# A change to a kernel

A Trainium2 kernel in raw Bass. Each change is traced through the code before it is run; then its result is given, and at the end why.

## The inputs

From the reference program:

~~~python
kernel_name = 'mk_xattn_ffn_d2_seqx_r8_96eee0'
~~~

The reference program's inputs, by name, type and shape:

~~~text
x: float32 [8, 256, 128]
ctx_1024: float32 [8, 256, 128]
itok_BxS_8_8191: int32 [8, 256]
itok_BxS2_1_8191: int32 [8, 256]
mask_BxSxS2_if1: int32 [8, 256, 256]
L0_xattn_wq_w: float32 [128, 128]
L0_xattn_wq_b: float32 [128]
L0_xattn_wk_w: float32 [128, 128]
L0_xattn_wk_b: float32 [128]
L0_xattn_wv_w: float32 [128, 128]
L0_xattn_wv_b: float32 [128]
L0_xattn_wo_w: float32 [128, 128]
L0_xattn_wo_b: float32 [128]
L0_ffn_Wg: float32 [128, 8]
L0_ffn_bg: float32 [8]
L0_ffn_W1: float32 [8, 128, 512]
L0_ffn_b1: float32 [8, 512]
L0_ffn_W2: float32 [8, 512, 128]
L0_ffn_b2: float32 [8, 128]
L1_xattn_W_q: float32 [128, 128]
L1_xattn_W_k: float32 [128, 128]
L1_xattn_W_v: float32 [128, 128]
L1_xattn_W_o: float32 [128, 128]
L1_ffn_W_fc: float32 [512, 128]
L1_ffn_W_proj: float32 [128, 512]
~~~

## The kernel

This version passes the check below. Parts that the changes do not touch are left out, as marked.

~~~python
from contextlib import ExitStack
import numpy as np
import concourse.bass as bass
from concourse import mybir
F32 = mybir.dt.float32
F16 = mybir.dt.float16
BF16 = mybir.dt.bfloat16
I32 = mybir.dt.int32
U32 = mybir.dt.uint32
ALU = mybir.AluOpType
ACT = mybir.ActivationFunctionType
AX = mybir.AxisListType
P = 128
B, S, D, H = 8, 256, 128, 16
DH = D // H
QT = S // P
NT = B * QT
HG = 4
NG = H // HG
NE, HID = 8, 512
# ... lines 21 to 24 left out
W_CHUNK = W_BLOCKS // B
# ... lines 26 to 36 left out
def constants():
    eye = np.eye(P, dtype=np.float32)
    before = np.triu(np.ones((P, P), np.float32), 1)
# ... lines 40 to 45 left out
    slope_col = np.tile(slopes.astype(np.float32), B)[:, None]
# ... lines 47 to 55 left out
def layer(index, sem):
    names = ["ctx_loaded", "norm_own", "xvar", "xrstd", "xn_ready", "xnT_done", "xnT_copied",
             "q_done", "q_copied", "k_done", "k_copied", "v_done", "v_copied", "q_hi", "q_lo",
# ... lines 59 to 61 left out
    ly = {n: sem(f"L{index}_{n}") for n in names}
    ly.update(index=index, bias=index == 0, position=index == 1)
    if ly["position"]:
# ... lines 65 to 69 left out
def build(nc, t, out):
    with ExitStack() as ctx:
        def sb(name, shape, dt=F32):
            return ctx.enter_context(nc.sbuf_tensor(name, shape, dt))
        def psum(name, shape, dt=F32):
            return ctx.enter_context(nc.psum_tensor(name, shape, dt))
        def sem(name):
            return ctx.enter_context(nc.semaphore(name))
        X = sb("X", [P, NT + QT, D])
        eye = sb("eye", [P, P])
        eye16 = sb("eye16", [P, P], F16)
        rows = sb("rows", [P, 3])
        W = {}
        for L in range(2):
            for n in "qkvo":
                W[n, L] = sb(f"w{n}{L}", [P, D])
        qkb = sb("qkb", [P, 3])
        qkbs = sb("qkbs", [P, 2])
        vb = sb("vb", [P, D])
        ob = sb("ob", [P, D])
        ctxT = [sb(f"ctxT{i}", [P, S]) for i in range(2)]
        xn = [sb(f"xn{i}", [P, QT, D]) for i in range(2)]
# ... lines 92 to 100 left out
        qf, kf = sb("qf", [P, S]), sb("kf", [P, S])
        q_hi = [sb(f"q_hi{i}", [P, S], F16) for i in range(2)]
        q_lo = [sb(f"q_lo{i}", [P, S], F16) for i in range(2)]
# ... lines 104 to 112 left out
        Pt = [sb(f"Pt{i}", [P, HG, QT * S]) for i in range(NG)]
# ... lines 114 to 116 left out
        attn = sb("attn", [P, QT, D])
# ... lines 118 to 131 left out
        mask_least = sb("mask_least", [P, 1])
        mask_hit = sb("mask_hit", [P, 1])
        mask_any = sb("mask_any", [P, 1], I32)
        mk = {n: sem(f"mask_{n}") for n in ("raw", "bias", "own", "count", "any")}
        layers = ly = [layer(0, sem), layer(1, sem)]
        loaded, loaded_x, loaded_late, pos_stored = sem("loaded"), sem("loaded_x"), sem("loaded_late"), sem("pos_stored")
        inited, zeroed = sem("inited"), sem("zeroed")
        N_LOADS, N_LOADS_X, N_LATE = 6, 4, 21
        N_PARTS_MADE = 8
        INIT_KEYS, INIT_TILES, INIT_SECOND, N_INIT = 15, 18, 23, 26
        pos_dram = nc.dram_tensor("pos_parts_dram", (B, H, KS, S), F16).ap()
        parts_made = sem("parts_made")
        w_ff = sb("w_ff", [P, W_BLOCKS, P])
        b1c = sb("b1c", [P, HC, NE])
        braw = sb("braw", [P, NE * D // P])
        brest = sb("brest", [P, NE * D // P])
        bparts = sb("bparts", [P, PARTS, NE * D // P], F16)
        b2rows = sb("b2rows", [P, NE * D], F16)
        ones16 = sb("ones16", [P, P], F16)
        wg = sb("wg", [P, NE])
        bg = sb("bg", [P, NE])
        xn2 = Pt[2][:, :, :].rearrange("p i (t d) -> p (i t) d", d=D)
        before = sb("before", [P, P])
# ... lines 155 to 158 left out
        onehot = sb("onehot", [P, NT, NE])
# ... lines 160 to 162 left out
        gate = sb("gate", [P, NT])
# ... lines 164 to 184 left out
        xn_dram = nc.dram_tensor("normed_x", (NT * P, D), F32).ap()
        ys_dram = nc.dram_tensor("sorted_y", (SLOT_TILES * P, D), F32).ap()
        gT = [sb(f"gT{i}", [P, S]) for i in range(2)]
        st_all = sb("st_all", [P, NT, 6])
        mv_all = sb("mv_all", [P, NT, 2])
        ve_all = sb("ve_all", [P, NT])
        rstd_all = sb("rstd_all", [P, NT])
        xt = [sb(f"xt{i}", [P, D]) for i in range(XT_BUFS)]
        x_t = [sb(f"x_t{i}", [P, P]) for i in range(X_BUFS)]
        w1_t = [sb(f"w1_t{i}", [P, HC, P]) for i in range(X_BUFS)]
        hf = [sb(f"hf{i}", [P, HID]) for i in range(HF_BUFS)]
        ysb = [sb(f"ysb{i}", [P, D]) for i in range(Y_BUFS)]
        yg = Pt[3][:, :, :].rearrange("p i (t d) -> p (i t) d", d=D)
# ... lines 198 to 204 stand in the diff
        wpr = sb("wpr", [P, HC, D])
        hr, h2 = ([Pt[n][:, 2 * i:2 * i + 2, :].rearrange("p a (k n) -> p (a k) n", k=QT) for i in range(2)]
                  for n in range(2))
        mem = [Pt[2 + i][:, :, :].rearrange("p i (k n) -> p (i k) n", n=S) for i in range(2)]
        spike = [sb(f"spike{i}", [P, STEPS, S], F16) for i in range(2)]
# ... lines 210 to 212 left out
        fin = [sb(f"fin{i}", [P, QT, D]) for i in range(2)]
        ff = {n: sem(f"ff_{n}") for n in ("norm_own", "var", "rstd", "xn", "xT", "xTc", "h", "relu", "sq", "y",
                                          "yc", "mem", "above", "spike", "count", "out", "stored0", "stored1")}
        block = ctx.enter_context(nc.Block())
        def slots_loop(eng, slot_fn):
            for s in range(-3, B + 1):
# ... lines 219 to 221 left out
        def exists(s, d):
            return s is None or 0 <= s + d < B
        def attention_on_tensor(pe, ly, masked, ffn=None):
# ... lines 225 to 241 left out
            def scores(b, i, nxt, cur):
                for hh in range(2):
                    h = 2 * i + hh
                    if nxt:
                        if h == 0:
                            pe.wait_ge(ly["q_tile"], 64 * (b + 2))
                            pe.wait_ge(ly["k_rep"], 48 * (b + 2))
                            if ly["position"]:
# ... lines 250 to 252 left out
                    if cur and hh == 0:
# ... lines 254 to 257 left out
                    for n in range(QT):
                        if nxt:
                            first = p1(b + 1, h, n)
                        if cur:
# ... lines 262 to 264 left out
                if cur:
                    second.then_inc(ly["p2_done"], 1)
            def pv(b, par, g):
# ... lines 268 to 270 left out
                for k in range(QT):
                    for i in range(HG):
                        mm = pe.matmul(M[O_BANK[g]][32 * i:32 * i + 32, 0:S], Vt[par][:, k, HG * g + i, :],
                                       Pt[g][:, i, k * S:(k + 1) * S], start=(k == 0), stop=(k == QT - 1))
# ... lines 275 to 281 left out
            def slot_fn(b, par, s):
                new, nxt, cur, old, older = (exists(s, d) for d in (2, 1, 0, -1, -2))
                par1 = 1 - par
                if s == -1 and ly["bias"]:
                    pe.wait_ge(loaded_x, 16 * N_LOADS_X)
                    pe.matmul(M[1][:, 0:D], vb[:, :], W["o", 0][:, :], start=True, stop=True).then_inc(ly["vb_turned"], 1)
                def pair(i):
                    scores(b, i, nxt, cur)
# ... lines 290 to 299 left out
                gate = s == B and ly["bias"]
                pair(0)
                if ffn and s == B:
                    pe.wait_ge(ly["exp_done"], 8 * B - 1)
# ... lines 304 to 307 left out
                if cur:
# ... lines 309 to 315 left out
                if new:
                    pe.wait_ge(ly["xn_ready"], b + 3)
                    if cur:
                        pe.wait_ge(ly["mT_copied"], 2 * b + 2)
                    elif nxt:
# ... lines 321 to 323 left out
                    for q in range(QT):
                        mm = pe.transpose(M[0][:, q * P:(q + 1) * P], xn[par][:, q, :], eye[:, :])
                    mm.then_inc(ly["xnT_done"], 1)
                if gate:
# ... lines 328 to 336 left out
                if gate:
# ... lines 338 to 397 left out
        def keys_on_scalar(act, ly, b, nxt):
# ... lines 399 to 407 left out
            if b == -2:
                act.wait_ge(ly["k_hi"], 1)
                if ly["bias"]:
                    act.wait_ge(inited, INIT_TILES)
                for block in (0, 2):
                    act.dma_start(Kt[0][block:P:4, :, :], k_hi[:, :]).then_inc(ly["k_rep"], 16)
        def attention_on_scalar(act, ly, ffn=None):
            def o_copy(b, par, g):
                act.wait_ge(ly["pv_done"], 4 * b + g + 1)
                act.activation(Osb[par][:, g, :], M[O_BANK[g]][:, 0:S], ACT.Identity,
                               bias=rows[:, 2:3] if ly["position"] else 0.0).then_inc(ly["o_copied"], 1)
            def slot_fn(b, par, s):
                new, nxt, cur, old, older = (exists(s, d) for d in (2, 1, 0, -1, -2))
                def exp(i):
# ... lines 422 to 435 left out
                exp(0)
                if old:
                    o_copy(b - 1, 1 - par, 3)
                if ffn and s == B:
                    ffn_start(ffn, -2)
                if cur:
                    m_copy(b, 1)
                exp(1)
# ... lines 444 to 448 left out
                exp(2)
                if new:
                    act.wait_ge(ly["q_done"], b + 3)
                    if nxt:
                        act.wait_ge(ly["q_lo"], b + 2)
                    act.activation(qf[:, :], M[0][:, 0:S], ACT.Identity, bias=qkbs[:, 0:1] if ly["bias"] else 0.0,
                                   scale=QK / float(np.sqrt(DH))).then_inc(ly["q_copied"], 1)
                    act.wait_ge(ly["q_copied"], b + 3)
                    if cur:
                        act.wait_ge(ly["q_tile"], 64 * (b + 1))
                    act.activation(q_hi[par][:, :], qf[:, :], ACT.Copy).then_inc(ly["q_hi"], 1)
                    if s == -2:
                        act.wait_ge(ly["q_hi"], 1)
                        for block in range(2):
                            act.dma_start(Qt[0][block:P:4, :, :], q_hi[par][:, :]).then_inc(ly["q_tile"], 16)
                exp(3)
                gate = s == B and ly["bias"]
                if gate:
# ... lines 467 to 472 left out
                if gate:
# ... lines 474 to 476 left out
                if nxt and ly["bias"]:
                    m_copy(b + 1, 0)
                exp(4)
                if ffn and s == B - 1:
                    ffn_start(ffn, -3)
                if nxt and ly["position"]:
                    m_copy(b + 1, 0)
                if cur:
# ... lines 485 to 487 left out
                exp(5)
                exp(6)
                if cur:
                    o_copy(b, par, 1)
                exp(7)
                if cur:
# ... lines 494 to 497 left out
        def norm_stats(v, b, own, var, applied=None):
            norm_sums(v, b, own)
            norm_moments(v, b, own, var, applied)
        def norm_sums(v, b, own):
            for q in range(QT):
                i = v.bn_stats(st6[:, q, :], X[:, b * QT + q, :])
            i.then_inc(own, 1)
        def norm_moments(v, b, own, var, applied):
            v.wait_ge(own, 2 * b + 1)
            carrier_on_vector(v)
            if applied:
                v.wait_ge(*applied)
            for q in range(QT):
                i = v.bn_aggr(mv[:, q, :], st6[:, q, :])
            i.then_inc(own, 1)
            v.wait_ge(own, 2 * b + 2)
            v.tensor_scalar(ve[:, :], mv[:, :, 1], EPS, None, ALU.add).then_inc(var, 1)
        def norm_apply(v, b, dst, rst, done):
            v.wait_ge(rst, b + 1)
            for q in range(QT):
                i = v.tensor_scalar(dst[:, q, :], X[:, b * QT + q, :], mv[:, q, 0:1], rstd[:, q:q + 1],
                                    ALU.subtract, ALU.mult)
            i.then_inc(done, 1)
        def norm_apply_on_gpsimd(pool, ly, b, nxt, par):
            pool.wait_ge(ly["xrstd"], b + 1)
            if nxt:
                pool.wait_ge(ly["xnT_done"], b - 1)
            for q in range(QT):
                i = pool.tensor_scalar(xn[par][:, q, :], X[:, b * QT + q, :], mv[:, q, 0:1], rstd[:, q:q + 1],
                                       ALU.subtract, ALU.mult)
            i.then_inc(ly["xn_ready"], 1)
        def norm_root(pool, b, var, rst):
            pool.wait_ge(var, b + 1)
            pool.tensor_tensor(rstd[:, :], ve[:, :], mhalf[:, 0:QT], ALU.pow).then_inc(rst, 1)
        def first_tiles_on_vector(v):
            v.tensor_scalar(Kt[0][:, :, :], Kt[0][:, :, :], rows[:, 0:1], None, ALU.add).then_inc(inited, 1)
            v.tensor_scalar(q_const[:, :, :], q_const[:, :, :], rows[0:KB, 1:2], None, ALU.add).then_inc(inited, 1)
        def other_tiles_on_vector(v):
            v.tensor_copy(eye16[:, :], eye[:, :]).then_inc(inited, 1)
            v.tensor_copy(eye_bf[:, :], eye[:, :]).then_inc(inited, 1)
            for i in range(1, NBUF):
                v.memset(Kt[i][:, :, :], 0.0).then_inc(inited, 1)
            v.memset(Vt[1][:, :, :, :], 0.0).then_inc(inited, 1)
            v.wait_ge(inited, INIT_SECOND)
            v.memset(Vt[1][:, :, :, DH], 1.0).then_inc(inited, 1)
            for i in range(1, NBUF):
                v.tensor_scalar(Kt[i][:, :, :], Kt[i][:, :, :], rows[:, 0:1], None, ALU.add).then_inc(inited, 1)
        def attention_on_vector(v, ly, ffn=None):
            def reduce(b, par, h):
# ... lines 547 to 549 left out
                v.tensor_reduce(nm[par][:, h // 8, :, h % HG, h // HG % 2], S1[h % 2][:, :, :], AX.X, ALU.max, negate=True)\
                 .then_inc(ly["max_done"], 1)
            def shift(b, par, half):
# ... lines 553 to 555 left out
                v.tensor_scalar(mparts[par][:, half, :, :, 0, :].rearrange("p q i g -> p (q i) g"),
                                nm[par][:, half, :, :, :].rearrange("p q i g -> p (q i) g"), 1.0 / MROW, None, ALU.mult) \
                 .then_inc(ly["m_parts"], 1)
            def o_norm(b, q):
# ... lines 560 to 564 left out
                    v.wait_ge(ly["aT_done"], b)
                v.tensor_tensor(attn[:, q, :].rearrange("p (h d) -> p h d", d=DH), ot[:, :, 0:DH],
                                rc[:, q, :].unsqueeze(2).to_broadcast([P, H, DH]), ALU.mult).then_inc(ly["ot_norm"], 1)
            def applied(b):
                if b:
                    return ly["xn_ready"], b
                return (layers[0]["xn_ready"], B) if ly["position"] else None
            def slot_fn(b, par, s):
                nxt, cur, old = (exists(s, d) for d in (1, 0, -1))
                ahead = s is None or s <= 5
                def r(i):
                    if nxt:
                        reduce(b + 1, 1 - par, 2 * i)
                        reduce(b + 1, 1 - par, 2 * i + 1)
                if cur and ly["bias"]:
                    shift(b, par, 1)
# ... lines 581 to 593 stand in the diff
                if s == -1 and ly["bias"]:
                    v.wait_ge(ly["vb_turned"], 1)
                    v.tensor_tensor(ob[:, :], ob[:, :], M[1][:, 0:D], ALU.add).then_inc(ly["ob_made"], 1)
                r(1)
                if s == B and ly["bias"]:
                    v.wait_ge(ly["pv_done"], NG * B - 1)
# ... lines 600 to 603 left out
                if s == -2 and ly["bias"]:
                    other_tiles_on_vector(v)
                if old:
                    o_norm(b - 1, 1)
                r(3)
                if nxt and ly["bias"]:
                    shift(b + 1, 1 - par, 0)
# ... lines 611 to 620 stand in the diff
                    gate_stats(v, 0, GATE_AHEAD * QT)
                    gate_variances(v, 0, GATE_AHEAD * QT)
                r(5)
                if nxt:
                    v.wait_ge(ly["v_done"], b + 2)
                    if old:
# ... lines 627 to 629 left out
                if ffn and s == B - 1:
                    ffn_start(ffn, -2)
                r(6)
                if old:
                    v.wait_ge(ly["op_done"], b)
                    if ly["bias"]:
                        v.wait_ge(ly["x_biased"], b)
                    x = X[:, (b - 1) * QT:b * QT, :].rearrange("p q d -> p (q d)")
                    v.tensor_tensor(x, M[1][:, 0:S], x, ALU.add).then_inc(ly["x_added"], 1)
                r(7)
            slots_loop(v, slot_fn)
        def key_rests_on_gpsimd(pool, ly, b, nxt):
# ... lines 642 to 644 left out
            pool.tensor_tensor(k_lo[:, :], kf[:, :], k_hi[:, :], ALU.subtract).then_inc(ly["k_lo"], 1)
        def attention_on_gpsimd(pool, ly):
            def parts(b, par, half):
# ... lines 648 to 654 left out
                pool.tensor_scalar(rest, own, 1.0 / MROW, 0.0, ALU.mult, ALU.add).then_inc(ly["own"], 1)
                pool.wait_ge(ly["own"], base + 1)
                pool.tensor_copy(part[0], rest).then_inc(ly["own"], 1)
                pool.wait_ge(ly["own"], base + 2)
                pool.tensor_tensor(rest, rest, part[0], ALU.subtract).then_inc(ly["own"], 1)
                pool.wait_ge(ly["own"], base + 3)
                pool.tensor_copy(part[1], rest).then_inc(ly["own"], 1)
                pool.wait_ge(ly["own"], base + 4)
# ... lines 663 to 692 stand in the diff
                if nxt and ly["bias"]:
                    pool.wait_ge(ly["ob_made"], 1)
                    pool.tensor_tensor(X[:, (b + 1) * QT:(b + 2) * QT, :], X[:, (b + 1) * QT:(b + 2) * QT, :],
# ... lines 696 to 701 stand in the diff
                    biases_on_gpsimd(pool)
                if s == 4 and ly["bias"]:
                    positions_on_gpsimd(pool)
            slots_loop(pool, slot_and_small_parts)
        def load_weights(sp, n):
            sp.dma_start(w_ff[:, W_CHUNK * n:W_CHUNK * n + W_CHUNK, :], t["w"][:, W_CHUNK * n:W_CHUNK * n + W_CHUNK, :]) \
# ... lines 708 to 710 left out
        def keys_on_sync(sp, ly, b, nxt):
# ... lines 712 to 722 left out
            if ly["position"]:
# ... lines 724 to 729 left out
        def attention_on_sync(sp, ly, late):
# ... lines 731 to 735 left out
            def slot_fn(b, par, s):
                new, nxt, cur = (exists(s, d) for d in (2, 1, 0))
                if new and cur:
                    sp.wait_ge(ly["v_done"], b + 1)
                    sp.wait_ge(ly["k_done"], b + 1)
                if s == -1 and ly["bias"]:
                    sp.wait_ge(inited, N_INIT)
                if new and not keys_ahead(ly, s):
                    context_on_sync(sp, ly, b, par)
                if cur:
                    rows_of_maximum(b, 1)
                    if ly["bias"]:
                        load_weights(sp, b)
                if new:
# ... lines 750 to 755 left out
                    if s > -2:
                        sp.wait_ge(ly["q_hi"], b + 3)
                        for block in range(2):
                            sp.dma_start(tile[block:P:4, :, :], q_hi[par][:, :]).then_inc(ly["q_tile"], 16)
                    sp.wait_ge(ly["q_lo"], b + 3)
                    sp.dma_start(tile[2:P:4, :, :], q_lo[par][:, :]).then_inc(ly["q_tile"], 16)
                    if not keys_ahead(ly, s):
                        keys_on_sync(sp, ly, b, nxt)
                if nxt:
                    rows_of_maximum(b + 1, 0)
                if s in (-1, 0, 1):
                    for dst, src in late[s + 1::3]:
# ... lines 768 to 773 stand in the diff
                ii = v.bn_stats(st_all[:, i, :], X[:, i, :])
            ii.then_inc(moe["norm_own"], 1)
        def gate_variances(v, start, end):
            n = 2 if start else 0
            v.wait_ge(moe["norm_own"], n + 1)
            for i in range(start, end):
                ii = v.bn_aggr(mv_all[:, i, :], st_all[:, i, :])
            ii.then_inc(moe["norm_own"], 1)
            v.wait_ge(moe["norm_own"], n + 2)
            v.tensor_scalar(ve_all[:, start:end], mv_all[:, start:end, 1], EPS, None, ALU.add).then_inc(moe["var"], 1)
        def gate_norms(v, start, end):
            v.wait_ge(moe["rstd"], 2 if start else 1)
            for b in range(start, end):
                for i in range(b * QT, b * QT + QT):
                    ii = v.tensor_scalar(xn2[:, i, :], X[:, i, :], mv_all[:, i, 0:1], rstd_all[:, i:i + 1],
                                         ALU.subtract, ALU.mult)
                ii.then_inc(moe["xn"], 1)
        def gate_on_vector(v):
            gate_stats(v, GATE_AHEAD * QT, NT)
            gate_variances(v, GATE_AHEAD * QT, NT)
            gate_norms(v, GATE_AHEAD, B)
            v.wait_ge(loaded_late, 16 * N_LATE)
            v.wait_ge(moe["gm"], B)
            v.tensor_tensor(logit[:, :, :], S1[0][:, 0, 0:NT * NE].rearrange("p (t e) -> p t e", e=NE),
                            bg[:, :].unsqueeze(1).to_broadcast([P, NT, NE]), ALU.add).then_inc(moe["logit"], 1)
# ... lines 799 to 804 left out
        def gate_products(pe, start, end):
            if start == 0:
                pe.wait_ge(loaded_late, 16 * N_LATE)
                pe.wait_ge(ly[0]["max_done"], H * B)
            for b in range(start, end):
                if b < B:
                    pe.wait_ge(moe["xn"], b + 1)
# ... lines 812 to 824 left out
        def gate_on_tensor(pe):
            gate_products(pe, GATE_AHEAD, B + 1)
            pe.wait_ge(moe["onehot"], 1)
            oh = onehot[:, :, :].rearrange("p t e -> p (t e)")
            pe.matmul(M[0][:, 0:P], before[:, :], oh, start=True, stop=True).then_inc(moe["ranks"], 1)
            pe.matmul(M[1][:, 0:P], ones32[:, :], oh, start=True, stop=True).then_inc(moe["ranks"], 1)
# ... lines 831 to 836 left out
        def gate_copies(act, start, end):
            for b in range(start, end):
# ... lines 839 to 843 left out
        def gate_on_scalar(act):
            gate_copies(act, GATE_AHEAD, B)
            act.wait_ge(moe["r"], 5)
            act.activation(t2[:, :, :].rearrange("p t e -> p (t e)"), t1[:, :, :].rearrange("p t e -> p (t e)"),
                           ACT.Exp).then_inc(moe["exp"], 1)
        def route_on_vector(v):
# ... lines 850 to 857 left out
            step(v.tensor_reduce(top[:, :], logit[:, :, :], AX.X, ALU.max))
            step(v.tensor_tensor(t1[:, :, :], logit[:, :, :], top[:, :].unsqueeze(2).to_broadcast(te), ALU.is_equal))
            step(v.tensor_tensor(t2[:, :, :], t1[:, :, :], num, ALU.mult))
            step(v.tensor_reduce(first[:, :], t2[:, :, :], AX.X, ALU.min))
            v.tensor_tensor(onehot[:, :, :], num, first[:, :].unsqueeze(2).to_broadcast(te), ALU.is_equal).then_inc(moe["onehot"], 1)
            step(v.tensor_tensor(t1[:, :, :], logit[:, :, :], top[:, :].unsqueeze(2).to_broadcast(te), ALU.subtract))
            v.wait_ge(moe["ranks"], 2)
            step(v.tensor_copy(tot[:, :, :], M[1][:, 0:P].rearrange("p (t e) -> p e t", e=NE)))
            step(v.tensor_tensor_scan(cum[:, :, :].rearrange("p e t -> p (e t)"), route_c[:, 1, :],
                                      tot[:, :, :].rearrange("p e t -> p (e t)"), 0.0, ALU.mult, ALU.add))
            step(v.tensor_scalar(cnt_i[:, :], cum[:, :, NT - 1], float(P - 1), None, ALU.add))
            step(v.tensor_scalar(cnt_s[:, :], cnt_i[:, :], 7, None, ALU.arith_shift_right))
            step(v.tensor_copy(ntile[:, :], cnt_s[:, :]))
            step(v.tensor_tensor_scan(tend[:, :], ones32[:, 0:NE], ntile[:, :], 0.0, ALU.mult, ALU.add))
            step(v.tensor_tensor(tstart[:, :], tend[:, :], ntile[:, :], ALU.subtract))
            step(v.tensor_tensor(rbase[:, :, :], cum[:, :, :], tot[:, :, :], ALU.subtract))
            step(v.scalar_tensor_tensor(rbase[:, :, :], tstart[:, :].unsqueeze(2).to_broadcast([P, NE, NT]), float(P),
                                        rbase[:, :, :], ALU.mult, ALU.add))
            step(v.tensor_tensor(cum[:, :, :], M[0][:, 0:P].rearrange("p (t e) -> p e t", e=NE), rbase[:, :, :], ALU.add))
            step(v.tensor_tensor(cum[:, :, :], cum[:, :, :], onehot[:, :, :].rearrange("p t e -> p e t"), ALU.mult))
            step(v.tensor_reduce(slotf[:, :], cum[:, :, :].rearrange("p e t -> p t e"), AX.X, ALU.add))
            v.tensor_copy(slot[:, :], slotf[:, :]).then_inc(moe["slots"], 1)
            v.wait_ge(moe["slots"], 1)
            step(v.tensor_scalar(tile_i[:, :], slot[:, :], 7, None, ALU.arith_shift_right))
            step(v.tensor_copy(tile_of[:, :], tile_i[:, :]))
            step(v.scalar_tensor_tensor(within[:, :], tile_of[:, :], -float(P), slotf[:, :], ALU.mult, ALU.add))
            ij = [P, NT, SLOT_TILES]
            step(v.tensor_tensor(is_tile_of[:, :, :], tile_of[:, :].unsqueeze(2).to_broadcast(ij),
                                 route_c[:, 2, 0:SLOT_TILES].unsqueeze(1).to_broadcast(ij), ALU.is_equal))
            v.tensor_tensor(token_at[:, :, :], is_tile_of[:, :, :], route_c[:, 3, 0:NT].unsqueeze(2).to_broadcast(ij),
                            ALU.mult).then_inc(moe["tokens_known"], 1)
# ... lines 889 to 895 left out
            step(v.tensor_tensor(cmp[:, :, :], tend[:, :].unsqueeze(1).to_broadcast(je),
                                 route_c[:, 2, 0:SLOT_TILES].unsqueeze(2).to_broadcast(je), ALU.is_le))
            step(v.tensor_reduce(expf[:, :], cmp[:, :, :], AX.X, ALU.add))
            v.tensor_scalar(expert[:, :], expf[:, :], float(NE - 1), None, ALU.min).then_inc(moe["slots"], 1)
            v.wait_ge(moe["exp"], 1)
            step(v.tensor_reduce(gsum[:, :], t2[:, :, :], AX.X, ALU.add))
            v.reciprocal(gate[:, :], gsum[:, :]).then_inc(moe["gate"], 1)
        def biases_on_gpsimd(pool):
            pool.wait_ge(loaded_late, 16 * N_LATE)
            pool.memset(b2rows[:, :], 0.0).then_inc(moe["bsplit"], 1)
            pool.tensor_scalar(brest[:, :], braw[:, :], WS, 0.0, ALU.mult, ALU.add).then_inc(moe["bsplit"], 1)
# ... lines 907 to 909 left out
            pool.tensor_tensor(brest[:, :], brest[:, :], bparts[:, 0, :], ALU.subtract).then_inc(parts_made, 1)
# ... lines 911 to 913 left out
            pool.tensor_tensor(bparts[:, 2, :], brest[:, :], bparts[:, 1, :], ALU.subtract).then_inc(moe["bsplit"], 1)
        def positions_on_gpsimd(pool):
            pool.tensor_copy(pos_f[:, :], pos_i[:, :]).then_inc(parts_made, 1)
            pool.wait_ge(parts_made, 3)
            pool.tensor_scalar(pos_r[:, :], pos_f[:, :], slope[:, 0:1], SC / MROW, ALU.mult, ALU.mult).then_inc(parts_made, 1)
# ... lines 919 to 921 left out
            pool.tensor_tensor(pos_r[:, :], pos_r[:, :], pos_parts[:, PARTS, :], ALU.subtract).then_inc(parts_made, 1)
# ... lines 923 to 925 left out
            pool.tensor_tensor(pos_parts[:, PARTS + 2, :], pos_r[:, :], pos_parts[:, PARTS + 1, :], ALU.subtract).then_inc(parts_made, 1)
        def mask_raw(n):
            return Pt[n][:, :, :].rearrange("p i n -> p (i n)").bitcast(I32)
# ... lines 929 to 934 left out
        def mask_on_vector(v, i):
            if i:
                v.wait_ge(mk["bias"], i)
                v.tensor_reduce(mask_min[:, i - 1:i], mask_bias[:, i - 1, :], AX.X, ALU.min).then_inc(mk["own"], 1)
            if i % 2 == 0:
                v.wait_ge(mk["raw"], 16 * (i // 2 + 1))
            v.tensor_scalar(mask_bias[:, i, :], mask_raw(i // 8)[:, i % 8 * S:i % 8 * S + S], 0.0, MASKED,
                            ALU.is_equal, ALU.mult).then_inc(mk["bias"], 1)
        def mask_count_on_vector(v):
            v.wait_ge(mk["bias"], NT)
            v.tensor_reduce(mask_min[:, NT - 1:NT], mask_bias[:, NT - 1, :], AX.X, ALU.min).then_inc(mk["own"], 1)
            v.wait_ge(mk["own"], NT)
            v.tensor_reduce(mask_least[:, :], mask_min[:, :], AX.X, ALU.min).then_inc(mk["own"], 1)
# ... lines 948 to 951 left out
        def mask_on_tensor(pe):
            pe.wait_ge(mk["own"], NT + 2)
            pe.wait_ge(moe["hf"], SLOT_TILES)
            pe.matmul(S2[0][:, 0, 0, 0:1], ones32[:, :], mask_hit[:, :], start=True, stop=True).then_inc(mk["count"], 1)
        def inputs_on_gpsimd(pool, start, end):
            for j in range(start, end):
                if j >= XT_BUFS:
                    pool.wait_ge(moe["tT"], j - XT_BUFS + 1)
                pool.indirect_dma_start(xt[j % XT_BUFS][:, :], None, xn_dram,
                                        bass.IndirectOffsetOnAxis(ap=source[:, j:j + 1].bitcast(U32), axis=0)) \
                    .then_inc(moe["xt"][j % XT_BUFS], 16)
        def gather(pool, start, end):
# ... lines 964 to 970 stand in the diff
            inputs_on_gpsimd(pool, 0, XT_BUFS)
            key_rests_on_gpsimd(pool, ly[1], -2, False)
            inputs_on_gpsimd(pool, XT_BUFS, SLOT_TILES)
# ... lines 974 to 980 stand in the diff
            for s in range(-3, SLOT_TILES + 2):
                slot_fn(s)
        def reused(b):
            return not isinstance(b, int) or b >= 2
        def normed_on_sync(sp, start, end):
            sp.wait_ge(moe["xn"], end)
            rows_out = xn_dram.rearrange("(i p) d -> p i d", p=P)
            sp.dma_start(rows_out[:, start * QT:end * QT, :], xn2[:, start * QT:end * QT, :]).then_inc(moe["xn_stored"], 16)
        def experts_on_sync(sp):
            context_on_sync(sp, ly[1], -2, 0)
            def store(j):
                sp.wait_ge(moe["ysb"], j + 1)
                sp.dma_start(ys_dram.rearrange("(j p) d -> j p d", p=P)[j, :, :], ysb[j % Y_BUFS][:, :]) \
# ... lines 994 to 1001 left out
        def experts_on_tensor(pe):
            pe.wait_ge(moe["slots"], 2)
            pe.wait_ge(moe["weights"], 16 * B)
            pe.wait_ge(moe["brows"], 16 * PARTS)
            first_keys_on_tensor(pe, ly[1])
            def second_weights(e, c):
                w = w_ff[:, NE * HC:, :].rearrange("p (e c) n -> p e (c n)", e=NE)
                return w[:, bass.ds(e, 1), c * P:(c + 1) * P].rearrange("p e n -> p (e n)")
            def experts_of(j, n):
                _, values = nc.values_load_multi_w_load_instructions(
                    expert[0:1, j:j + n], engines=[mybir.EngineType.PE], min_val=0, max_val=NE - 1,
                    skip_runtime_bounds_check_because="a tile's expert is a count of experts, clamped to the last")
                return values
            def first(j):
                pe.wait_ge(moe["w1"], j + 1)
                pe.wait_ge(moe["xc"], j + 1)
                if j >= H_BUFS:
                    pe.wait_ge(moe["hf"], j - H_BUFS + 1)
# ... lines 1020 to 1023 left out
            def turn(j):
# ... lines 1025 to 1027 left out
                if j >= 2:
                    pe.wait_ge(moe["xc"], j - 1)
                pe.transpose(M[j % 2][:, 0:P], xt[j % XT_BUFS][:, :], eye[:, :]).then_inc(moe["tT"], 1)
            def second(j, e):
                pe.wait_ge(moe["hf"], j + 1)
                if j >= 2:
                    pe.wait_ge(moe["ysb"], j - 1)
                o = S1[j % 2][:, 0, 0:D]
                for c in range(HC):
                    pe.matmul(o, hf[j % HF_BUFS][:, c * P:(c + 1) * P], second_weights(e, c), start=(c == 0), stop=False)
                pe.matmul(o, ones16[:, :], b2rows[:, bass.ds(e * D, D)], start=False, stop=True).then_inc(moe["y"], 1)
# ... lines 1039 to 1050 left out
        def experts_on_scalar(act):
            keys_on_scalar(act, ly[1], -2, False)
            act.wait_ge(moe["slots"], 2)
            for j in range(SLOT_TILES):
# ... lines 1055 to 1058 left out
                for c in range(HC):
                    i = act.activation(hf[j % HF_BUFS][:, c * P:(c + 1) * P],
                                       S2[j % H_BUFS // 2][:, j % 2, c // 2, (c % 2) * P:(c % 2 + 1) * P],
                                       ACT.Silu, bias=b1c[:, c, bass.ds(e, 1)])
                i.then_inc(moe["hf"], 1)
        def experts_on_vector(v):
            def w1_of(e):
                w = w_ff[:, 0:NE * HC, :].rearrange("p (e c) n -> p e (c n)", e=NE)
                return w[:, bass.ds(e, 1), :].rearrange("p e n -> p (e n)")
            v.wait_ge(moe["slots"], 2)
            v.wait_ge(moe["weights"], 16 * B)
            def slot_fn(s):
                if is_tile(s + 3):
# ... lines 1072 to 1075 left out
                    v.tensor_copy(w1_t[j % X_BUFS][:, :, :].rearrange("p c n -> p (c n)"),
                                  w1_of(e)).then_inc(moe["w1"], 1)
                    v.wait_ge(moe["tT"], j + 1)
                    v.tensor_copy(x_t[j % X_BUFS][:, :], M[j % 2][:, 0:P]).then_inc(moe["xc"], 1)
                if is_tile(s - 1):
                    j = s - 1
                    v.wait_ge(moe["y"], j + 1)
                    if j >= Y_BUFS:
                        v.wait_ge(moe["stored"][j % Y_BUFS], 16 * (j // Y_BUFS))
                    v.tensor_copy(ysb[j % Y_BUFS][:, :], S1[j % 2][:, 0, 0:D]).then_inc(moe["ysb"], 1)
                if 0 <= s - 3 < NT:
                    mask_on_vector(v, s - 3)
# ... lines 1088 to 1100 stand in the diff
            for s in range(-1, 2):
                slot_fn(s, s % 2, s)
            with eng.Fori(1, 2) as i:
                for par in range(2):
                    slot_fn(2 * i + par, par, None)
            for s in range(4, 10):
                slot_fn(s, s % 2, s)
        def ffn_on_vector(v):
            def apply(b, par):
                if reused(b):
                    v.wait_ge(ff["xT"], b - 1)
                norm_apply(v, b, xn[par], ff["rstd"], ff["xn"])
            def membrane(b, par, new):
# ... lines 1114 to 1117 left out
                for k in range(1, STEPS):
                    if k > 1:
                        v.wait_ge(ff["mem"], base + 2 * k - 2)
                    elif not isinstance(b, int) or b >= 1:
                        v.wait_ge(ff["mem"], base)
                    v.scalar_tensor_tensor(tmp[:, :], mem[par][:, k - 1, :], BETA, mem[par][:, 0, :], ALU.mult, ALU.add) \
                        .then_inc(ff["mem"], 1)
                    v.wait_ge(ff["mem"], base + 2 * k - 1)
                    v.scalar_tensor_tensor(mem[par][:, k, :], mem[par][:, k - 1, :], 1.0, tmp[:, :], ALU.is_gt, ALU.subtract,
# ... lines 1127 to 1129 left out
            def result(b, par):
# ... lines 1131 to 1133 left out
                v.scalar_tensor_tensor(fin[par][:, :, :].rearrange("p q d -> p (q d)"), S1[1][:, 0, :], 1.0 / STEPS,
                                       X[:, bass.ds(QT * b, QT), :].rearrange("p q d -> p (q d)"),
                                       ALU.mult, ALU.add).then_inc(ff["out"], 1)
            def slot_fn(b, par, s):
                if exists(s, 3):
                    norm_stats(v, b + 3, ff["norm_own"], ff["var"], (ly[1]["xn_ready"], B) if s == -3 else None)
# ... lines 1140 to 1146 left out
        def ffn_on_gpsimd(pool):
            for b in range(B):
                norm_root(pool, b, ff["var"], ff["rstd"])
        def ffn_on_tensor(pe):
            def slot_fn(b, par, s):
                if s == -1:
                    pe.wait_ge(ly[1]["x_added"], B)
# ... lines 1154 to 1161 left out
                if exists(s, 3):
                    pe.wait_ge(ff["xn"], b + 4)
                    if s != -3:
                        pe.wait_ge(ff["xTc"], b + 3)
                    for q in range(QT):
                        mm = pe.transpose(S1[0][:, q, 0:P], xn[1 - par][:, q, :], eye[:, :])
                    mm.then_inc(ff["xT"], 1)
                if exists(s, 1):
# ... lines 1170 to 1172 left out
                    for q in range(QT):
                        for c in range(HC):
                            mm = pe.matmul(M[1 - par][:, q * D:(q + 1) * D], h2[1 - par][:, c, q * P:(q + 1) * P], wpr[:, c, :],
# ... lines 1176 to 1186 left out
        def ffn_on_scalar(act):
            def slot_fn(b, par, s):
                if exists(s, -1):
# ... lines 1190 to 1192 left out
                    act.activation(above[:, :, :], mem[1 - par][:, 0:STEPS, :], ACT.Relu, bias=minus_one[:, :]) \
# ... lines 1194 to 1220 left out
        def ffn_on_sync(sp):
            for b in range(B):
# ... lines 1223 to 1225 left out
            for par in range(2):
                sp.wait_ge(ff[f"stored{par}"], 16 * (B // 2))
        @block.sync
        def _(sp):
            first = QT * 2
            context_on_sync(sp, ly[0], -2, 0)
            for dst, src in [(W["k", 0][:, :], t["wk0"]), (X[:, 0:first, :], t["x"][:, 0:first, :]), (W["q", 0][:, :], t["wq0"])]:
                sp.dma_start(dst, src).then_inc(loaded, 16)
            for dst, src in [(X[:, first:NT, :], t["x"][:, first:NT, :]), (W["v", 0][:, :], t["wv0"]),
# ... lines 1235 to 1240 left out
            late += [(pos_i[b * H:(b + 1) * H, :], t["pos"][b:b + 1, :].partition_broadcast(H)) for b in range(B)]
            assert len(late) == N_LATE
            sp.wait_ge(inited, INIT_TILES)
# ... lines 1244 to 1251 left out
            normed_on_sync(sp, GATE_AHEAD, B)
# ... lines 1253 to 1266 left out
        def _(act):
# ... lines 1268 to 1271 left out
            act.wait_ge(inited, 1)
            act.activation(table_warm[:, :], mhalf[:, 0:1], ACT.Exp).then_inc(warmed, 1)
            act.wait_ge(inited, INIT_KEYS)
# ... lines 1275 to 1279 left out
            attention_on_scalar(act, ly[1], ffn)
            ffn_loop(act, ffn)
        @block.vector
        def _(v):
            v.memset(mhalf[:, :], -0.5).then_inc(inited, 1)
            v.memset(minus_one[:, :], -1.0).then_inc(inited, 1)
            v.memset(ones32[:, :], 1.0).then_inc(inited, 1)
            v.memset(ones16[:, :], 1.0 / WS).then_inc(inited, 1)
            v.memset(X[:, NT:NT + QT, :], 0.0).then_inc(inited, 1)
            v.memset(Kt[0][:, :, :], 0.0).then_inc(inited, 1)
            v.memset(q_const[:, :, :], 0.0).then_inc(inited, 1)
            for i in range(2):
                v.memset(mparts[i][:, :, :, :, :, :], 0.0).then_inc(inited, 1)
            v.memset(Vt[0][:, :, :, :], 0.0).then_inc(inited, 1)
            v.wait_ge(inited, 10)
            for i in range(2):
                v.memset(mparts[i][:, :, :, :, PARTS:2 * PARTS, :].rearrange("p a q i k g -> p (a q i) (k g)"), MROW).then_inc(inited, 1)
            v.memset(Vt[0][:, :, :, DH], 1.0).then_inc(inited, 1)
            v.wait_ge(loaded, 16 * N_LOADS)
            v.tensor_scalar(qkbs[:, 0:1], qkb[:, 0:1], QK / float(np.sqrt(DH)), None, ALU.mult).then_inc(inited, 1)
            v.tensor_scalar(qkbs[:, 1:2], qkb[:, 1:2], QK, None, ALU.mult).then_inc(inited, 1)
            v.tensor_scalar(vb[:, :], ones32[:, :], qkb[:, 2:3], None, ALU.mult).then_inc(inited, 1)
            attention_on_vector(v, ly[0])
# ... lines 1303 to 1326 left out
def kernel(**inputs):
# ... lines 1328 to 1332 left out
    arrays = {
        "x": lay(a["x"].reshape(NT, P, D).transpose(1, 0, 2)),
# ... lines 1335 to 1340 left out
        "w": lay(np.concatenate([a["L0_ffn_W1"].transpose(1, 0, 2).reshape(P, NE * HC, P),
                                 a["L0_ffn_W2"].reshape(NE, HC, P, D).transpose(2, 0, 1, 3).reshape(P, NE * HC, D)], axis=1)),
        "braw": lay(a["L0_ffn_b2"].reshape(P, NE * D // P)),
        "b1c": lay(a["L0_ffn_b1"].reshape(NE, HC, P).transpose(2, 1, 0)),
        "wfc": lay(a["L1_ffn_W_fc"].T),
        "wpr": lay(a["L1_ffn_W_proj"].T.reshape(HC, P, D).transpose(1, 0, 2)),
# ... lines 1347 to 1356 left out
    out = nc.dram_tensor("out", (B, S, D), F32, kind="ExternalOutput").ap()
# ... lines 1358 to 1360 left out
~~~

## The check

Each version is built for the chip and then run in the instruction-level simulator with its race detector on. The run must end, and the outputs must be finite and agree with the reference within bounds. A version can fail by a data race, a semaphore race, a deadlock, NaN or inf, wrong values, a read of memory that it has not written, or a refusal by the build. The simulator fills memory that was never written with NaN and refuses most reads of bytes that still belong to an earlier tile.

## Change 1, to the kernel above

~~~diff
--- before.py
+++ after.py
@@ -198,7 +198,7 @@
         moe = {n: sem(f"moe_{n}") for n in (
             "weights", "bsplit", "brows", "xn_stored", "rows_known", "tokens_known", "sourced", "source",
             "norm_own", "var", "rstd", "xn", "xT", "xTc", "gm", "logit",
-            "r", "exp", "gate", "onehot", "ranks", "slots", "tT", "xc", "w1", "h", "hf", "y", "ysb", "gathered0", "gathered1", "gathered", "x")}
+            "r", "exp", "gate", "onehot", "ranks", "slots", "tT", "xc", "w1", "h", "hf", "y", "ysb", "gathered0", "gathered1", "gathered2", "gathered3", "gathered", "x", "scaled", "mixed")}
         moe["xt"] = [sem(f"moe_xt{i}") for i in range(XT_BUFS)]
         moe["stored"] = [sem(f"moe_stored{i}") for i in range(Y_BUFS)]
         wfc = sb("wfc", [P, HID])
@@ -581,13 +581,25 @@
                 r(0)
                 if s == -1 and ly["bias"]:
                     v.wait_ge(loaded_x, 16 * N_LOADS_X)
-                gathering = ly["position"] and s == -1
-                if s == -2 and ly["position"]:
-                    v.wait_ge(moe["gathered1"], 16 * QT)
-                    add_experts(v, QT, 2 * QT)
-                if ahead and cur:
+                if ly["position"] and s < 0:
+                    if s == -1:
+                        add_experts(v, 2)
+                    if s != -2:
+                        norm_sums(v, b + 3, ly["norm_own"])
+                    norm_moments(v, b + 3, ly["norm_own"], ly["xvar"], applied(b + 3))
+                    if s == -3:
+                        add_experts(v, 1)
+                        norm_sums(v, 1, ly["norm_own"])
+                    if s < -1:
+                        norm_apply(v, b + 3, xn[1 - par], ly["xrstd"], ly["xn_ready"])
+                    if s == -2:
+                        v.wait_ge(ly["q_hi"], 1)
+                        v.tensor_tensor(q_lo[par][:, :], qf[:, :], q_hi[par][:, :], ALU.subtract).then_inc(ly["q_lo"], 1)
+                elif ahead and cur:
+                    if ly["position"] and b + 3 >= MIX:
+                        v.wait_ge(moe["mixed"], b + 3 - MIX + 1)
                     norm_sums(v, b + 3, ly["norm_own"])
-                elif ahead and not gathering:
+                elif ahead:
                     norm_stats(v, b + 3, ly["norm_own"], ly["xvar"], applied(b + 3))
                 if s == -3 and ly["bias"]:
                     first_tiles_on_vector(v)
@@ -611,10 +623,8 @@
                 r(4)
                 if ahead and cur:
                     norm_moments(v, b + 3, ly["norm_own"], ly["xvar"], applied(b + 3))
-                if gathering:
-                    v.wait_ge(moe["gathered"], 16 * (NT - 2 * QT))
-                    add_experts(v, 2 * QT, NT)
-                    norm_stats(v, b + 3, ly["norm_own"], ly["xvar"], applied(b + 3))
+                if ly["position"] and s == -1:
+                    add_experts(v, 3)
                 if ffn and s == B - 1:
                     ffn_start(ffn, -3)
                 if s == B - 1 and ly["bias"]:
@@ -663,30 +673,29 @@
                 pool.tensor_tensor(part[2], rest, part[1], ALU.subtract).then_inc(ly["m_parts"], 1)
             def slot_fn(b, par, s):
                 new, nxt, cur = (exists(s, d) for d in (2, 1, 0))
-                gathering = ly["position"] and s == -1
                 if cur and ly["position"]:
                     parts(b, par, 1)
-                if s < 0 and not gathering:
+                if s < 0 and ly["position"]:
+                    norm_root(pool, b + 3, ly["xvar"], ly["xrstd"])
+                    if s == -3:
+                        gather(pool, 2 * QT + 1, 2 * QT + 2)
+                    if s == -2:
+                        gather(pool, 2 * QT + 2, 2 * QT + 8)
+                elif s < 0:
                     norm_root(pool, b + 3, ly["xvar"], ly["xrstd"])
                     norm_apply_on_gpsimd(pool, ly, b + 3, nxt, 1 - par)
-                if s == -3 and ly["position"]:
-                    gather(pool, 2 * QT, 2 * QT + 3)
-                elif s == -3:
+                if s == -3 and ly["bias"]:
                     key_rests_on_gpsimd(pool, ly, -2, False)
                 if new:
                     if cur:
                         pool.wait_ge(ly["q_tile"], 64 * (b + 1))
-                    pool.wait_ge(ly["q_hi"], b + 3)
-                    pool.tensor_tensor(q_lo[par][:, :], qf[:, :], q_hi[par][:, :], ALU.subtract).then_inc(ly["q_lo"], 1)
+                    if s > -2 or ly["bias"]:
+                        pool.wait_ge(ly["q_hi"], b + 3)
+                        pool.tensor_tensor(q_lo[par][:, :], qf[:, :], q_hi[par][:, :], ALU.subtract).then_inc(ly["q_lo"], 1)
                     if cur and ly["position"]:
                         parts(b + 1, 1 - par, 0)
                     if not keys_ahead(ly, s):
                         key_rests_on_gpsimd(pool, ly, b, nxt)
-                    elif ly["position"]:
-                        gather(pool, 2 * QT + 3, NT)
-                    if gathering:
-                        norm_root(pool, b + 3, ly["xvar"], ly["xrstd"])
-                        norm_apply_on_gpsimd(pool, ly, b + 3, nxt, 1 - par)
                 if 0 <= s <= 5:
                     norm_root(pool, b + 3, ly["xvar"], ly["xrstd"])
                     norm_apply_on_gpsimd(pool, ly, b + 3, nxt, 1 - par)
@@ -696,6 +705,11 @@
                                        ob[:, :].unsqueeze(1).to_broadcast([P, QT, D]), ALU.add).then_inc(ly["x_biased"], 1)
                 if nxt and ly["position"] and not (new and cur):
                     parts(b + 1, 1 - par, 0)
+                if ly["position"] and s == -1:
+                    norm_apply_on_gpsimd(pool, ly, b + 3, nxt, 1 - par)
+                    gather(pool, 2 * QT + 8, NT)
+                if ly["position"] and 0 <= s < B - MIX:
+                    mix_on_gpsimd(pool, b + MIX)
             def slot_and_small_parts(b, par, s):
                 slot_fn(b, par, s)
                 if s == 3 and ly["bias"]:
@@ -768,6 +782,7 @@
                         sp.dma_start(dst, src).then_inc(loaded_late, 16)
             slots_loop(sp, slot_fn)
         GATE_AHEAD = B - 2
+        MIX = 4
         def gate_stats(v, start, end):
             v.wait_ge(ly[0]["x_added"], end // QT)
             for i in range(start, end):
@@ -964,7 +979,7 @@
             for i in range(start, end):
                 pool.indirect_dma_start(yg[:, i, :], None, ys_dram,
                                         bass.IndirectOffsetOnAxis(ap=slot[:, i:i + 1].bitcast(U32), axis=0)) \
-                    .then_inc(moe[f"gathered{i // QT}" if i < 2 * QT else "gathered"], 16)
+                    .then_inc(moe[f"gathered{i // QT}" if i < MIX * QT else "gathered"], 16)
         def gather_on_gpsimd(pool):
             pool.wait_ge(moe["source"], 1)
             pool.wait_ge(moe["xn_stored"], 16 * 2)
@@ -974,7 +989,7 @@
             pool.wait_ge(moe["slots"], 1)
             for i in range(Y_BUFS):
                 pool.wait_ge(moe["stored"][i], 16 * len(range(i, SLOT_TILES, Y_BUFS)))
-            gather(pool, 0, 2 * QT)
+            gather(pool, 0, 2 * QT + 1)
         def is_tile(j):
             return 0 <= j < SLOT_TILES
         def tiles_loop(slot_fn):
@@ -1088,13 +1103,22 @@
             tiles_loop(slot_fn)
             mask_count_on_vector(v)
             v.wait_ge(moe["gate"], 1)
-            v.wait_ge(moe["gathered0"], 16 * QT)
-            add_experts(v, 0, QT)
-        def add_experts(v, start, end):
-            for i in range(start, end):
+            add_experts(v, 0)
+        def add_experts(v, b):
+            v.wait_ge(moe[f"gathered{b}"], 16 * QT)
+            for i in range(b * QT, b * QT + QT):
                 ii = v.scalar_tensor_tensor(X[:, i, :], yg[:, i, :], gate[:, i:i + 1], X[:, i, :], ALU.mult, ALU.add)
             ii.then_inc(moe["x"], 1)
-            v.wait_ge(moe["x"], 1 if start == 0 else 2 if start == QT else 3)
+            v.wait_ge(moe["x"], b + 1)
+        def mix_on_gpsimd(pool, b):
+            ys = yg[:, b * QT:b * QT + QT, :]
+            if b == MIX:
+                pool.wait_ge(moe["gate"], 1)
+                pool.wait_ge(moe["gathered"], 16 * (NT - MIX * QT))
+            pool.tensor_tensor(ys, ys, gate[:, b * QT:b * QT + QT].unsqueeze(2).to_broadcast([P, QT, D]), ALU.mult) \
+                .then_inc(moe["scaled"], 1)
+            pool.wait_ge(moe["scaled"], b - MIX + 1)
+            pool.tensor_tensor(X[:, b * QT:b * QT + QT, :], X[:, b * QT:b * QT + QT, :], ys, ALU.add).then_inc(moe["mixed"], 1)
         def ffn_start(slot_fn, s):
             slot_fn(s, s % 2, s)
         def ffn_loop(eng, slot_fn):
~~~

### Trace

**Step 1. The hunks in order.**
1. `moe` gains semaphores `gathered2`, `gathered3`, `scaled` and `mixed`.
2. Vector, layer 1, s<0: norm work, `add_experts(1)`, `add_experts(2)`, two `norm_apply` calls into `xn`, and `q_lo` for s=-2. For `b + 3 >= MIX` a wait on `mixed` is added.
3. Vector, s=-1 after `r(4)`: `add_experts(v, 3)` replaces the wait for all of `gathered` and the adds of tiles 4..15.
4. GpSimd: `norm_root` comes first at s<0, with gathers 5 and then 6..11. The `q_lo` for s=-2 is dropped.
5. GpSimd: apply of block 2 and gathers 12..15 at the end of s=-1, `mix_on_gpsimd(b + 4)` at s=0..3.
6. `MIX = 4`.
7. Tiles 0..7 count on `gathered0..3`, tiles 8..15 on `gathered`.
8. `gather_on_gpsimd` issues tiles 0..4.
9. `add_experts` works per block, and `mix_on_gpsimd` scales `yg` in place and adds it to `X`.

**Step 2. Gather counts.** NT = 16 and QT = 2. Tiles 0..4 are issued first, 5 at s=-3, 6..11 at s=-2, 12..15 at s=-1. Every tile is issued once. Each of `gathered0..3` reaches 32, and `add_experts` waits for `16 * QT` = 32. `gathered` gets 8 increments of 16 = 128, and the mix waits for `16 * (NT - MIX * QT)` = 128. These are full totals, so no partial DMA count is trusted.

**Step 3. Norm semaphores on Vector.** At s=-3, sums(0) makes `norm_own` 1, moments(0) waits 1, makes it 2 and waits 2, and sums(1) makes it 3. At s=-2, moments(1) waits 3 and makes it 4. At s=-1, sums(2) makes 5 and moments(2) makes 6. Does sums(1) overwrite `st6` under `bn_aggr`(0)? The wait for `2 * b + 2` closes it. Is `mv` overwritten before its use? moments(1) waits `xn_ready` >= 1 and moments(2) waits 2, and both values come from Vector's own applies.

**Step 4. `xn_ready` and `rstd`.** Increments 1 and 2 come from Vector, 3 from GpSimd. GpSimd's third follows `norm_root(2)`, which waits `xvar` >= 3, and that follows Vector's wait for `xn_ready` >= 2. The change of incrementing engine is therefore ordered. `rstd` for block 1 is written after `xvar` >= 2, which follows the finished apply(0).

**Step 5. `q_lo` moved to Vector.** At s=-2 par is 0, so `q_lo[0]` is written after `q_hi` >= 1. ScalarE at s=-1 waits `q_lo` >= `b + 2` = 1 before it rewrites `qf`. GpSimd's next `q_lo` waits `q_hi` >= 2, which comes after that. No two increments of `q_lo` can be exchanged.

**Step 6. Is there a cycle at the start?** `xn_ready` 1 needs `xrstd` 1, which GpSimd gives first in s=-3. At s=-2 GpSimd needs `xvar` 2, which Vector gives before it waits for `q_hi`. At s=-1 `norm_root(2)` needs `xvar` 3, behind `r(0)` on block 0, whose `q_tile` 64 comes from slot -2. `add_experts(3)` needs tiles 6 and 7, issued at s=-2. None of these printed waits closes a cycle.

**Step 7. `mixed` against the sums.** The mixes at s=0..3 give `mixed` 1..4. Vector at s=1 waits `3 + 1 - 4 + 1` = 1, and at s=4 it waits 4. Reads of `X` by the sums are covered. In-place scaling followed by the add is separated by `scaled` >= 1..4. Each operand is in SBUF, as GpSimd needs.

**Step 8. Lifetime of `yg`.** The declaration is unchanged: `yg = Pt[3][:, :, :].rearrange("p i (t d) -> p (i t) d", d=D)`. `Pt[3]` is `[P, 4, 512]`, 2048 fp32 per partition, and `yg` is 16 × 128 = 2048: the whole buffer. Tile i occupies floats 128i to 128i+127. Tiles 8..15 are floats 1024..2047, which is `Pt[3][:, 2:4, :]`.
Who else uses those bytes in layer 1? The product is `pe.matmul(M[O_BANK[g]]..., Vt[par][:, k, HG * g + i, :], Pt[g][:, i, k * S:(k + 1) * S]`. For g=3, i=2 and 3 these are heads 14 and 15, with no alternation by `par`. The probabilities of each block must be put there for every `cur` slot, beginning with s=0. The body of `exp` is left out, but the printed matmul reads fix the location.

**Step 9. Does anything hold ScalarE and TensorE off until the mixes end?** The removed block had `v.wait_ge(moe["gathered"], 16 * (NT - 2 * QT))` and `add_experts(v, 2 * QT, NT)` at s=-1, so `yg` was finished with on Vector before that slot's last reductions, on which block 0's softmax depends. Now the mixes of blocks 4, 5, 6 and 7 stand at GpSimd slots 0, 1, 2 and 3.
At s=0 GpSimd runs `parts(b, par, 1)`, `q_lo`, `parts` for block 1, `key_rests_on_gpsimd`, `norm_root(3)` and its apply, then the mix. The second scores of block 0 need `parts(0, ·, 1)`, early in that slot. Nothing printed makes them need `mixed`. `mixed` is awaited only by Vector, first at s=1, after `r(0)`.

**Step 10. Follow the bytes.** GpSimd's mix(4) reads and rewrites floats 1024..1279 = `Pt[3][:, 2, 0:256]`, head 14. The probabilities of head 14 of block 0 go there in the same slot. The last printed wait of GpSimd on ScalarE in that slot is `q_hi` >= 3, before `exp(3)`; heads 14 and 15 belong to the later `exp(7)`. The gathers of tiles 12..15, issued at the end of s=-1, write floats 1536..2047 (head 15), and their completion is awaited by the mix alone.
Mixes 5, 6 and 7 use tiles 10..15 after block 0's probabilities have taken those bytes, and their scaling rewrites a buffer that `pv` reads. So both lost expert outputs and damaged probabilities follow in values too. Engines run independently except through semaphores, as the Trainium skill's architecture page says, so slot numbers order nothing.

**Step 11. Weighing.** Semaphore totals, the early norm work and the moved `q_lo` hold. The fault is the longer life of `yg` inside `Pt[3]`: gathers and mixes on one side, exponentials and the value products on the other, with no order between them. Wrong values would follow as well, but the race detector should meet the unordered access first. The forecast is a data race on `Pt[3]` near slot 0 of layer 1.

Verdict before the run: it fails with a data race (chance of passing: 4 in 100).

### Result

The version failed with a data race.

~~~text
RaceCondition: Single-core race (core 0)
WRITE(Pt3) without proper synchronization with prior op WRITE(Pt3) which is Pool instruction #140, but this WRITE is only synchronized with Pool instructions through #135.
Prior Instruction I-889 :  PL TensorTensor wait:S[moe_gathered]>=128 out=[dt.float32@Pt3_set+1024:[[2048, 128], [1, 256]]] in=[dt.float32@Pt3_set+1024:[[2048, 128], [1, 256]], dt.float32@gate_set+8:[[16, 128], [1, 2], [0, 128]]] op=AluOpType.mult  update:S[moe_scaled]++1
Current Instruction I-2484 : ACT Activation wait:S[L1_p2_done]>=7 out=[dt.float32@Pt3_set+1024:[[2048, 128], [1, 1024]]] in=[dt.float32@S2_0_set:[[1024, 128], [1, 1024]], 0, 0.00390625, 0] func=ActivationFunctionType.Exp  update:S[L1_exp_done]++1
~~~

## Trying a fix

Steps 8 to 10 found it: Pool #140 (I-889) is mix(4)'s scaling at Pt3+1024; I-2484 is the exponential, ordered only through #135. Gathered rows need storage the attention never writes. `w_ff[:, 0:NT, :]` fits, its expert reads finishing before the `stored` waits; more waits would undo the deferral.

~~~diff
--- before.py
+++ after.py
@@ -195,5 +195,5 @@
         hf = [sb(f"hf{i}", [P, HID]) for i in range(HF_BUFS)]
         ysb = [sb(f"ysb{i}", [P, D]) for i in range(Y_BUFS)]
-        yg = Pt[3][:, :, :].rearrange("p i (t d) -> p (i t) d", d=D)
+        yg = w_ff[:, 0:NT, :]
         moe = {n: sem(f"moe_{n}") for n in (
             "weights", "bsplit", "brows", "xn_stored", "rows_known", "tokens_known", "sourced", "source",
~~~

The slice holds 16 × 128 fp32, exactly `yg`, and takes no new space. Expert reads of `w_ff` precede `y`, `ysb` and `stored`, all awaited before the first gather, so late gathers and mixes no longer meet exponentials or value products. Counts stay unchanged. The risks are an unprinted layer 1 use of `w_ff` and a second race, perhaps on `X` or `xn`, that this one hid; the printed waits speak against the latter. Chance of passing: 84 in 100.

The patched version deadlocked.

~~~text
DeadlockException: Deadlock detected!
simulate(): machine quiescent with 12 timeline(s) still parked — deadlock:
  The program has branches, so an instruction said to be still to come may never run.
  Core 0: DVE is stuck at I-4566 (BNStats, kernel.py:503): moe_mixed (Sem227) is 4 and must be >= 5. Everything found on this core that adds to it has run; PL I-1001 (TensorTensor, kernel.py:1121) is the last in program order.
  Core 0: SP is stuck at I-499 (DMACopy, kernel.py:773): L1_q_hi (Sem159) is 7 and must be >= 8. ACT I-2722 (Activation, kernel.py:459) would add 1, but comes 4 instructions after I-2716, where ACT is stuck.
  Core 0: ACT is stuck at I-2716 (Activation, kernel.py:428): L1_p2_done (Sem172) is 42 and must be >= 43. PE I-10659 (Matmult, kernel.py:235) would add 1, but comes 8 instructions after I-10650, where PE is stuck; 21 more instructions would add to it
~~~

### A second try, on top of the first

The first race is gone, and a fault it hid now shows. Vector is stuck at I-4566, a BNStats of `norm_sums`: `moe_mixed` is 4 and 5 is asked. GpSimd mixes only for `0 <= s < B - MIX`, four blocks, 4 to 7. But `ahead` holds up to s=5, where `b + 3` is 8, the padding block of `X`, zeroed by the memset of `X[:, NT:NT + QT, :]`. The added wait `v.wait_ge(moe["mixed"], b + 3 - MIX + 1)` then asks for 8 - 4 + 1 = 5, which nothing supplies. Step 7 stopped at s=4. ACT, at 42 of 43 `L1_p2_done`, and SP, at 7 of 8 `L1_q_hi`, likely park behind Vector. The wait has to be limited to real blocks; a fifth mix would have no gathered rows.

~~~diff
--- before.py
+++ after.py
@@ -597,5 +597,5 @@
                         v.tensor_tensor(q_lo[par][:, :], qf[:, :], q_hi[par][:, :], ALU.subtract).then_inc(ly["q_lo"], 1)
                 elif ahead and cur:
-                    if ly["position"] and b + 3 >= MIX:
+                    if ly["position"] and MIX <= b + 3 < B:
                         v.wait_ge(moe["mixed"], b + 3 - MIX + 1)
                     norm_sums(v, b + 3, ly["norm_own"])
~~~

Vector now waits for `mixed` 1 to 4 at s=1 to 4 and for nothing at s=5, where the sums read only zeroed padding that no mix writes. The wait for 4 already covers block 7 and every later residual add, since Vector's own order follows it. `norm_own` counts do not move. Slots 5 to 8 and the final feed-forward stage had not run through before, so a late reuse of a buffer could still show, though the change touches nothing there. Chance of passing: 90 in 100.

The patched version passed the check.

The runs confirm both faults, and the patched version, not run on a chip, passes. It cures them: moved storage removes the race and the bound removes a wait that nothing could satisfy, with the late gathers and mixes kept. It gives up only the sharing of `Pt[3]`. "though the change touches nothing there" is false: the change's `mixed` wait was reached at s=5. The claim about ACT and SP leans on left-out lines.

## Why change 1 failed

The deciding rule is architectural, from the Trainium skill's overview: engines run independently except through semaphores. Before the change, Vector had waited for the gathers and finished with `yg` before the last of the reductions on which layer 1's first softmax depends, which kept the shared bytes safe. A chip would be harmed: expert outputs of the later mixes can be lost under probabilities. For the second fault, a wait for at least a count needs increments that add up to that count, padding slots included.

The trace in hindsight. The forecast was right. Steps 8 to 10 decided it, by the size of `yg` and the removed wait.

Step 11 is false in "Semaphore totals ... hold". Step 7 stopped at s=4, one slot before the wait that hung. The patched version does not have this fault.

Step 10 is doubtful in "heads 14 and 15 belong to the later `exp(7)`". With one `p2_done` per pair, the writer that the message names waits for the seventh, so it is likely `exp(6)`. That claim rested on the left-out body of `exp`. The lost outputs and damaged probabilities in step 10 were not shown by a run.

To carry over. When the last use of an aliased buffer moves to another engine and a later slot, check who next writes the host buffer and whether a semaphore orders it. Run each newly added wait through its last slot against the total of the increments.
